# A change to a kernel

A Trainium2 kernel in raw Bass. Each change is traced through the code before it is run; then its result is given, and at the end why.

## The reference

~~~python
import numpy as np
import jax
import jax.numpy as jnp
def _softmax(x, axis=-1):
    return jax.nn.softmax(x, axis=axis)
def _gelu(x):
    return jax.nn.gelu(x, approximate=True)
def _silu(x):
    return jax.nn.silu(x)
def _sigmoid(x):
    return jax.nn.sigmoid(x)
def _layernorm(x, axis=-1, eps=1e-05):
    m = jnp.mean(x, axis=axis, keepdims=True)
    v = jnp.var(x, axis=axis, keepdims=True)
    return (x - m) / jnp.sqrt(v + eps)
def _scatter_add(tgt, idx, src, axis=0):
    return tgt.at[idx].add(src)
def _segment_sum(src, seg, n):
    return jax.ops.segment_sum(src, seg, n)
kernel_name = 'mk_macaron_d1_jaxref_r8_b718cc'
def setup_inputs(seed: int=0):
    np.random.seed(seed)
    _w = jnp.asarray
    def _L0_attn_setup():
        import jax, jax.numpy as jnp
        import numpy as np
        import math
        D_MODEL = 128
        N_HEADS = 16
        D_HEAD = D_MODEL // N_HEADS
        MAX_SEQ_LEN = 256
        BASE = 10000.0
        def _rope_tables(L):
            pos = jnp.arange(L, dtype=jnp.float32)[:, None]
            freqs = jnp.exp(-math.log(BASE) * jnp.arange(0, D_HEAD, 2, dtype=jnp.float32) / D_HEAD)
            angles = pos * freqs
            return (jnp.sin(angles), jnp.cos(angles))
        def _apply_rope(x, sin, cos):
            s = sin[None, :, None, :]
            c = cos[None, :, None, :]
            x_even, x_odd = (x[..., ::2], x[..., 1::2])
            rot_even = x_even * c - x_odd * s
            rot_odd = x_even * s + x_odd * c
            return jnp.stack([rot_even, rot_odd], axis=-1).reshape(x.shape)
        key = jax.random.key(seed)
        k0, k1, k2, k3, k4 = jax.random.split(key, 5)
        B, L = (2, 256)
        scale = 1.0 / math.sqrt(D_MODEL)
        return {'x': jax.random.normal(k0, (B, L, D_MODEL), dtype=jnp.float32), 'W_q': jax.random.normal(k1, (D_MODEL, D_MODEL), dtype=jnp.float32) * scale, 'W_k': jax.random.normal(k2, (D_MODEL, D_MODEL), dtype=jnp.float32) * scale, 'W_v': jax.random.normal(k3, (D_MODEL, D_MODEL), dtype=jnp.float32) * scale, 'W_o': jax.random.normal(k4, (D_MODEL, D_MODEL), dtype=jnp.float32) * scale}
    _L0_attn_in = _L0_attn_setup()
    def _L0_ffn_setup():
        import jax, jax.numpy as jnp
        import numpy as np
        B, S, H, F, E = (1, 256, 128, 256, 8)
        def _swiglu(x, wg, wu, wd):
            return jax.nn.silu(x @ wg.T) * (x @ wu.T) @ wd.T
        key = jax.random.key(seed)
        ks = jax.random.split(key, 8)
        sc = 1.0 / np.sqrt(H)
        scf = 1.0 / np.sqrt(F)
        return {'hidden_states': jax.random.normal(ks[0], (B, S, H), jnp.float32), 'gate_w': jax.random.normal(ks[1], (E, H), jnp.float32) * sc, 'shared_gate': jax.random.normal(ks[2], (F, H), jnp.float32) * sc, 'shared_up': jax.random.normal(ks[3], (F, H), jnp.float32) * sc, 'shared_down': jax.random.normal(ks[4], (H, F), jnp.float32) * scf, 'r_gate': jax.random.normal(ks[5], (E, F, H), jnp.float32) * sc, 'r_up': jax.random.normal(ks[6], (E, F, H), jnp.float32) * sc, 'r_down': jax.random.normal(ks[7], (E, H, F), jnp.float32) * scf}
    _L0_ffn_in = _L0_ffn_setup()
    _d = {'L0_attn_x': _L0_attn_in['x'], 'L0_attn_W_q': _L0_attn_in['W_q'], 'L0_attn_W_k': _L0_attn_in['W_k'], 'L0_attn_W_v': _L0_attn_in['W_v'], 'L0_attn_W_o': _L0_attn_in['W_o'], 'L0_ffn_gate_w': _L0_ffn_in['gate_w'], 'L0_ffn_shared_gate': _L0_ffn_in['shared_gate'], 'L0_ffn_shared_up': _L0_ffn_in['shared_up'], 'L0_ffn_shared_down': _L0_ffn_in['shared_down'], 'L0_ffn_r_gate': _L0_ffn_in['r_gate'], 'L0_ffn_r_up': _L0_ffn_in['r_up'], 'L0_ffn_r_down': _L0_ffn_in['r_down']}
    _x0 = _d['L0_attn_x']
    _d['L0_attn_x'] = jax.random.normal(jax.random.fold_in(jax.random.key(seed), 1), (8, 256, 128), dtype=_x0.dtype)
    del _x0
    return _d
def reference(L0_attn_x, L0_attn_W_q, L0_attn_W_k, L0_attn_W_v, L0_attn_W_o, L0_ffn_gate_w, L0_ffn_shared_gate, L0_ffn_shared_up, L0_ffn_shared_down, L0_ffn_r_gate, L0_ffn_r_up, L0_ffn_r_down):
    def _L0_attn_ref(x, W_q, W_k, W_v, W_o):
        import jax, jax.numpy as jnp
        import numpy as np
        import math
        D_MODEL = 128
        N_HEADS = 16
        D_HEAD = D_MODEL // N_HEADS
        MAX_SEQ_LEN = 256
        BASE = 10000.0
        def _rope_tables(L):
            pos = jnp.arange(L, dtype=jnp.float32)[:, None]
            freqs = jnp.exp(-math.log(BASE) * jnp.arange(0, D_HEAD, 2, dtype=jnp.float32) / D_HEAD)
            angles = pos * freqs
            return (jnp.sin(angles), jnp.cos(angles))
        def _apply_rope(x, sin, cos):
            s = sin[None, :, None, :]
            c = cos[None, :, None, :]
            x_even, x_odd = (x[..., ::2], x[..., 1::2])
            rot_even = x_even * c - x_odd * s
            rot_odd = x_even * s + x_odd * c
            return jnp.stack([rot_even, rot_odd], axis=-1).reshape(x.shape)
        B, L, _ = x.shape
        sin, cos = _rope_tables(L)
        q = (x @ W_q.T).reshape(B, L, N_HEADS, D_HEAD)
        k = (x @ W_k.T).reshape(B, L, N_HEADS, D_HEAD)
        v = (x @ W_v.T).reshape(B, L, N_HEADS, D_HEAD)
        q = _apply_rope(q, sin, cos)
        k = _apply_rope(k, sin, cos)
        scores = jnp.einsum('blhd,bshd->bhls', q, k) / math.sqrt(D_HEAD)
        weights = jax.nn.softmax(scores, axis=-1)
        out = jnp.einsum('bhls,bshd->blhd', weights, v).reshape(B, L, D_MODEL)
        return out @ W_o.T
    def _L0_ffn_ref(hidden_states, gate_w, shared_gate, shared_up, shared_down, r_gate, r_up, r_down):
        import jax, jax.numpy as jnp
        import numpy as np
        B, S, H, F, E = (1, 256, 128, 256, 8)
        def _swiglu(x, wg, wu, wd):
            return jax.nn.silu(x @ wg.T) * (x @ wu.T) @ wd.T
        b, s, h = hidden_states.shape
        x = hidden_states.reshape(-1, h)
        shared_out = _swiglu(x, shared_gate, shared_up, shared_down)
        logits = x @ gate_w.T
        top_id = jnp.argmax(logits, axis=-1)
        score = jax.nn.sigmoid(jnp.max(logits, axis=-1))
        xs = x * score[:, None]
        def body(acc, ws):
            wg, wu, wd, e = ws
            xe = jnp.where((top_id == e)[:, None], xs, 0.0)
            return (acc + _swiglu(xe, wg, wu, wd), None)
        acc0 = jnp.zeros_like(x)
        routed_out, _ = jax.lax.scan(body, acc0, (r_gate, r_up, r_down, jnp.arange(E)))
        return (shared_out + routed_out).reshape(b, s, h)
    x = L0_attn_x
    x = x + 0.5 * _L0_ffn_ref(_layernorm(x, axis=-1), L0_ffn_gate_w, L0_ffn_shared_gate, L0_ffn_shared_up, L0_ffn_shared_down, L0_ffn_r_gate, L0_ffn_r_up, L0_ffn_r_down)
    x = x + _L0_attn_ref(_layernorm(x, axis=-1), L0_attn_W_q, L0_attn_W_k, L0_attn_W_v, L0_attn_W_o)
    x = x + 0.5 * _L0_ffn_ref(_layernorm(x, axis=-1), L0_ffn_gate_w, L0_ffn_shared_gate, L0_ffn_shared_up, L0_ffn_shared_down, L0_ffn_r_gate, L0_ffn_r_up, L0_ffn_r_down)
    return x
_drawn_inputs = setup_inputs
def setup_inputs(seed=0):
    import zlib
    import numpy as np
    out = dict(_drawn_inputs(seed))
    spreads = {}
    factors = {}
    for name, (base, spread) in spreads.items():
        noise = np.random.default_rng([zlib.crc32(name.encode()), seed]).standard_normal(out[name].shape)
        drawn = base * np.exp(spread * noise) if base else spread * noise
        out[name] = jnp.asarray(drawn.astype(out[name].dtype))
    for name, factor in factors.items():
        out[name] = (out[name] * factor).astype(out[name].dtype)
    return out
~~~

## The kernel

This version passes the check below. Parts that the changes do not touch are left out, as marked.

~~~python
from contextlib import ExitStack
import concourse.bass as bass
from concourse import mybir
from concourse.alu_op_type import AluOpType as ALU
import numpy as np
ACT = mybir.ActivationFunctionType
AX = mybir.AxisListType
F32 = mybir.dt.float32
BF16 = mybir.dt.bfloat16
I32 = mybir.dt.int32
U32 = mybir.dt.uint32
P = 128
D = 128
B, L = 8, 256
H, DH = 16, 8
F = 256
E = 8
N = B * L
TILES = N // P
CHUNK = 4
CHUNKS = TILES // CHUNK
# ... lines 22 to 35 left out
QUADS = H // 4
def build(nc, x_in, wqkv_in, wo_in, wgate_in, shgu_in, shdn_in, rgu_in, rdn_in, tab_in, tabb_in, out):
    ctx = ExitStack()
    with ctx:
        def sb(name, shape, dt):
            return ctx.enter_context(nc.sbuf_tensor(name, shape, dt))
        def sem(name):
            return ctx.enter_context(nc.semaphore(name))
# ... lines 44 to 47 left out
        wo = sb("wo", [D, D], F32)
        wgate = sb("wgate", [D, E], F32)
        shgu = sb("shgu", [D, 2 * F], F32)
# ... lines 51 to 54 left out
        tabb = sb("tabb", [P, TABB_COLS], BF16)
# ... lines 56 to 69 left out
        identb = tabb[:, 0:P]
        upper = tabb[:, P:2 * P]
        onesb = tabb[:, 2 * P:3 * P]
# ... lines 73 to 123 left out
        parts = [sb(f"parts{u}", [P, 2, 2, 2, H // 2, KROWS], BF16) for u in range(2)]
        qkT = [sb(f"qkT{u}", [P, 2, 2, H // 4, L], BF16) for u in range(2)]
        vstage = sb("vstage", [P, 2, 2, D], F32)
        vx = [sb(f"vx{u}", [P, 2, H, 32], F32) for u in range(2)]
        negmax = sb("negmax", [P, 2, 2, H], F32)
        mrem = sb("mrem", [P, 2, H // 2], F32)
# ... lines 130 to 133 left out
        oT = sb("oT", [D, L], F32)
        bank = [ctx.enter_context(nc.psum_tensor(f"bank{i}", [P, 512], F32)) for i in range(8)]
        work, sbank, stbank, pvbank = bank[0:2], bank[2:4], bank[4:7], bank[7]
        gate_bank, up_bank, down_bank, rank_bank = bank[4:6], bank[6:8], bank[1], bank[2]
        gT_bank, gu_bank, hT_bank, ry_bank = bank[4:6], bank[6:8], bank[3], bank[2]
        logits_bank = ((bank[3], bank[7]), (bank[3], bank[0]))
# ... lines 140 to 143 left out
        def turned_bank(n, c):
            return bank[2 * n + c % 2]
        x_loaded = sems("x_loaded", CHUNKS)
# ... lines 147 to 150 left out
        xT_filled, xT_copied = sem("xT_filled"), sem("xT_copied")
# ... lines 152 to 163 left out
        uses = ["qkv0", "qkv1", "mb", "back", "oT", "wo", "ma", "xT"]
        lag = dict(qkv0=2, qkv1=2, back=-1, mb=0, oT=-1, wo=-1, ma=1, xT=3)
        filled = {n: sem("filled_" + n) for n in uses}
        emptied = {n: sem("emptied_" + n) for n in uses}
# ... lines 168 to 171 left out
        st_filled, exp_done, pv_done, pv_copied = sem("st_filled"), sem("exp_done"), sem("pv_done"), sem("pv_copied")
# ... lines 173 to 183 left out
        HH = H // 2
# ... lines 185 to 189 left out
        class Turn:
            def __init__(self, i):
                self.i, self.u, self.v = i, i % 2, 1 - i % 2
                has = lambda k: 0 <= i + k < B
                self.e, self.m, self.pr, self.nx, self.nx2, self.f = (has(k) for k in (0, 1, 2, 3, 4, -1))
            def unit(self, n):
                k = n + H - HH + AHEAD
                b, half, k = (self.i + k // H, k % H // HH, k % HH)
                return (b, half, k) if 0 <= b < B else None
            def early(self, late):
                c = self.i - late - (B - CHUNKS)
                return c if 0 <= c < CHUNKS - 1 else None
        def work_of(name):
            return work[uses.index(name) % 2]
        def st_bank(i, h):
            return (H * i + h) % 3
        def attention(turn):
            for i in range(-2, B + 1):
# ... lines 208 to 213 left out
        def _(sp):
            def turn_rows(b, half, t):
                u, s = b % 2, slice(t * P, (t + 1) * P)
                sp.wait_ge(part3, 2 * b + t + 1)
                if b >= 2:
                    sp.wait_ge(st_filled, H * (b - 2) + HH * (half + 1))
# ... lines 220 to 230 left out
            sp.dma_start(tabb[:], tabb_in).then_inc(tab_loaded, 16)
            sp.dma_start(wgate[:], wgate_in).then_inc(gate_loaded, 16)
            for c in range(1, CHUNKS):
                sp.dma_start(x[:, c * CHUNK:(c + 1) * CHUNK, :], xv[c]).then_inc(x_loaded[c], 16)
            sp.dma_start(shgu[:], shgu_in).then_inc(shw_loaded, 16)
# ... lines 236 to 241 left out
            sp.dma_start(wo[:], wo_in).then_inc(aw_loaded, 16)
            for n in range(2):
# ... lines 244 to 262 left out
                if n == 0:
                    attention_rows(range(1, B))
# ... lines 265 to 270 left out
        def _(pool):
# ... lines 272 to 276 left out
            def ffn_rstd(n, c):
                pool.wait_ge(ln_stats, n * CHUNKS + c + 1)
# ... lines 279 to 302 left out
            for c in range(CHUNKS):
# ... lines 304 to 308 left out
            for u in range(2):
                v5 = vx[u][:].rearrange("p t (f s g) c -> p (t f) s g c", f=2, s=2)
                for s_ in range(2):
                    g.memset(v5[:, :, s_, :, 16 + s_:17 + s_], 1.0).then_inc(consts_set, 1)
                for t in range(2):
                    g.memset(part_at(u, t, 1, slice(MCOL, MCOL + 3)), 1.0).then_inc(consts_set, 1)
            def turn(T, piece=None):
                i, u, v = T.i, T.u, T.v
                def split_max(b, half):
                    w, h0 = b % 2, half * HH
                    pool.wait_ge(s_reduced, H * b + HH * half + HH)
                    m = negmax[:, w, :, h0:h0 + HH]
                    mc = [parts[w][:, :, half, 0, :, MCOL + k] for k in range(3)]
                    st.link(g.tensor_copy(mc[0], m))
                    st.link(g.tensor_tensor(mrem[:], m, mc[0], ALU.subtract))
                    st.link(g.tensor_copy(mc[1], mrem[:]))
                    g.tensor_tensor(mc[2], mrem[:], mc[1], ALU.subtract).then_inc(m_split, 1)
                def clear_max_parts():
                    pool.wait_ge(filled["mb"], i + 1)
                    for t in range(2):
                        g.memset(part_at(u, t, 0, slice(MCOL, MCOL + 3)), 0.0)
                def rotate(t):
                    pool.wait_ge(roped, 2 * (i + 2) + t + 1)
                    g.tensor_tensor(rot[:, t, :], rc[:, t, :], rs[:, t, :], ALU.add).then_inc(rotated, 1)
                def remainder(t):
                    pool.wait_ge(part1, 2 * (i + 2) + t + 1)
                    for q in range(2):
                        cols = slice(q * D, (q + 1) * D)
                        ins = g.tensor_tensor(by_half(rem[:, t, cols]), by_half(rot[:, t, cols]), part_at(u, t, q, slice(2 * DH, 3 * DH)), ALU.subtract)
                    ins.then_inc(rem_ready, 1)
                def third(t):
                    pool.wait_ge(part2, 2 * (i + 2) + t + 1)
                    for q, at in ((0, 3), (1, 0)):
                        ins = g.tensor_tensor(
                            part_at(u, t, q, slice(at * DH, (at + 1) * DH)), by_half(rem[:, t, q * D:(q + 1) * D]),
                            part_at(u, t, q, slice(5 * DH, 6 * DH)), ALU.subtract)
                    ins.then_inc(part3, 1)
                def values(t):
                    vs = vstage[:, v, t, :].rearrange("p (f s g d) -> p f s g d", f=2, s=2, g=4)
                    vd = vx[v][:, t].rearrange("p (f s g) c -> p f s g c", f=2, s=2)
                    for k in range(2):
                        ins = g.tensor_copy(vd[:, :, k, :, k * DH:(k + 1) * DH], vs[:, :, k])
                    if t == 1:
                        ins.then_inc(vx_ready, 1)
                def inverse_std():
                    pool.wait_ge(a_stats, i + 4)
                    st.link(g.tensor_scalar_add(rstd2[:, v, :], meanvar2[:, v, :, 1], EPS))
                    g.tensor_tensor(rstd2[:, v, :], rstd2[:, v, :], neghalf[:, 0:2], ALU.pow).then_inc(a_rstd, 1)
                def normalise_rows(t):
                    pool.wait_ge(a_rstd, i + 4)
                    g.tensor_scalar(xn2[:, v, t, :], x[:, 2 * (i + 3) + t, :], meanvar2[:, v, t, 0:1], rstd2[:, v, t:t + 1],
                                    ALU.subtract, ALU.mult).then_inc(a_xn, 1)
# ... lines 361 to 367 stand in the diff
                    inverse_std()
                    return
                if i == -2:
                    return
                if i == -1:
                    rotate(0)
                    rotate(1)
                    remainder(0)
                    remainder(1)
                    third(0)
                    third(1)
                    spread_values()
                    split_max(0, 0)
                    inverse_std()
                    normalise_rows(0)
                    normalise_rows(1)
                    return
                if T.e:
                    split_max(i, 1)
                if T.pr:
                    rotate(0)
                    rotate(1)
                    clear_max_parts()
                if T.nx:
                    inverse_std()
                if T.pr:
                    remainder(0)
                if T.nx:
                    normalise_rows(0)
                if T.pr:
                    remainder(1)
                if T.nx:
                    normalise_rows(1)
                if T.pr:
                    third(0)
                if T.m:
                    split_max(i + 1, 0)
                if T.pr:
                    third(1)
                if T.m:
                    spread_values()
                if T.early(0) is not None:
                    ffn_rstd(1, T.early(0))
            def beside_routed(j):
                if j == 13:
                    turn(Turn(-3), "deviation")
                if j == 15:
                    turn(Turn(-2), "deviation")
            scatter_results(0)
            attention(turn)
            scatter(1, 0, range(BEFORE_RSTD))
            ffn_rstd(1, CHUNKS - 1)
# ... lines 420 to 423 left out
        def _(act):
            a = nc.scalar
            def copy_chunk(n, c):
                act.wait_ge(xT_filled, n * CHUNKS + c + 1)
                a.copy(xnT[:, c * 512:(c + 1) * 512], turned_bank(n, c)[:]).then_inc(xT_copied, 1)
# ... lines 429 to 435 left out
            def silu(n, c):
                act.wait_ge(sg_filled, n * CHUNKS + c + 1)
                if n * CHUNKS + c:
                    act.wait_ge(sh_ready, n * CHUNKS + c)
                for k in range(2):
                    ins = a.activation(sgate[:, k, :], gate_bank[k][:], ACT.Silu)
                    ins.then_inc(ssilu, 1)
            def ffn(n):
                if n == 0:
                    copy_chunk(n, 0)
                    copy_chunk(n, 1)
                    tanh(n, 0)
                    copy_chunk(n, 2)
                    copy_chunk(n, 3)
                    scale(n, 0, range(FIRST[0]))
                    tanh(n, 1)
                    silu(n, 0)
                    scale(n, 1, range(FIRST[0], 10))
                    silu(n, 1)
                    scale(n, 1, range(10, TILES))
                    silu(n, 2)
                else:
                    scale(n, 0, range(HELD, FIRST[1]))
                    silu(n, 1)
                    copy_chunk(n, CHUNKS - 1)
                    tanh(n, 1)
                    silu(n, 2)
                    scale(n, 1, range(FIRST[1], TILES))
                silu(n, 3)
                r = n * SLOT_TILES
                def copy_gT(j):
                    act.wait_ge(gT_filled, r + j + 1)
                    a.copy(xgT[:, j % 2, :], gT_bank[j % 2][:, 0:P]).then_inc(gT_copied, 1)
                def turn(j, u, has):
                    if has(1):
                        act.wait_ge(gu_filled, r + j + 2)
                        if r + j + 1 >= 2:
                            act.wait_ge(rh_ready, r + j)
                        a.activation(rsg[:, 1 - u, :], gu_bank[1 - u][:, 0:F], ACT.Silu).then_inc(rsilu, 1)
                    if has(3):
                        copy_gT(j + 3)
                    if has(0):
                        act.wait_ge(hT_filled, r + j + 1)
                        if r + j >= 2:
                            act.wait_ge(ry_filled, r + j - 1)
                        a.copy(rhT[:, u, :, :].rearrange("p k s -> p (k s)"), hT_bank[:, 0:2 * P]).then_inc(hT_copied, 1)
                    if n == 0 and j >= 21 and j < 23:
                        attention_turn(Turn(-2), j - 21)
                copy_gT(0)
                copy_gT(1)
                routed(turn)
            def attention_turn(T, piece=None):
                i, u, v = T.i, T.u, T.v
# ... lines 489 to 495 stand in the diff
                    act.wait_ge(filled[name], seq + 1)
                    a.copy(qkT[w][:, half, 0].rearrange("p r s -> p (r s)"), work_of(name)[:].bitcast(BF16)).then_inc(emptied[name], 1)
                def part(t, rows, src, into, ready, done):
                    act.wait_ge(ready, 2 * (i + 2) + t + 1)
                    if ready is rotated and i >= 0:
                        act.wait_ge(filled["mb"], i + 1)
                    for q in range(2):
                        part_of = by_half(src[:, t, q * D:(q + 1) * D])
                        dst = part_at(u, t, q, slice(0, MCOL)).rearrange("p f h (s d) -> p f h s d", s=6)[:, :, :, into[q], :]
                        ins = a.copy(dst, part_of.unsqueeze(3).to_broadcast([P, 2, HH, rows, DH]))
                    ins.then_inc(done, 1)
                def copy_turned():
                    act.wait_ge(filled["xT"], i + 4)
                    a.copy(xnT2[:, v, :], work_of("xT")[:, 0:L]).then_inc(emptied["xT"], 1)
                first = lambda t: part(t, 3, rot, (slice(0, 6, 2), slice(1, 4)), rotated, part1)
                second = lambda t: part(t, 2, rem, (slice(1, 6, 4), slice(4, 6)), rem_ready, part2)
                if piece is not None:
                    first(piece)
                    return
                if i == -2:
                    second(0)
                    second(1)
                    copy_turned()
                    return
                for n in range(H):
                    if T.e:
                        exponentials(n)
# ... lines 523 to 529 stand in the diff
                    if n == 4 and T.pr:
                        first(0)
                    if n == 6 and T.pr:
                        first(1)
                    if n == 7 and T.pr:
                        second(0)
                    if n == (8 if i == -1 else 9) and T.pr:
                        second(1)
                    if n == 8 and T.f:
                        act.wait_ge(filled["oT"], i)
# ... lines 540 to 546 stand in the diff
                    if i == B and n == 0:
                        a.activation(table_use[:, 2:3], neghalf[:, 0:1], ACT.Silu)
                        scale(1, 0, range(HELD))
            act.wait_ge(consts_set, 2)
            a.activation(table_use[:, 0:1], neghalf[:, 0:1], ACT.Silu)
            for u in range(2):
                a.copy(parts[u][:].bitcast(F32).rearrange("p t f q h c -> p (t f q h c)"), zero[:].to_broadcast([P, 2048])).then_inc(buffers_cleared, 1)
            ffn(0)
            attention(attention_turn)
            ffn(1)
        @block.vector
        def _(dve):
            v_ = nc.vector
            st = Steps(dve, dve_step)
            def normalise(o_, x_, mv, r_):
                return v_.tensor_scalar(o_, x_, mv, r_, ALU.subtract, ALU.mult)
            def moments(n, c):
                if n == 0:
                    dve.wait_ge(x_loaded[c], 16)
                else:
                    dve.wait_ge(emptied["wo"], 2 * c + 2)
                for i in range(c * CHUNK, (c + 1) * CHUNK):
                    ins = v_.bn_stats(stats[:, i, :], x[:, i, :])
                st.link(ins)
                for i in range(c * CHUNK, (c + 1) * CHUNK):
                    ins = v_.bn_aggr(meanvar[:, i, :], stats[:, i, :])
                ins.then_inc(ln_stats, 1)
            def normalise_chunk(n, c):
                dve.wait_ge(ln_rstd, n * CHUNKS + c + 1)
                for i in range(c * CHUNK, (c + 1) * CHUNK):
                    ins = normalise(xn[:, i, :], x[:, i, :], meanvar[:, i, 0:1], rstd[:, i:i + 1])
                    ins.then_inc(xn_ready, 1)
            def copy_chunk(n, c):
                dve.wait_ge(xT_filled, n * CHUNKS + c + 1)
                v_.tensor_copy(xnT[:, c * 512:(c + 1) * 512], turned_bank(n, c)[:]).then_inc(xT_copied, 1)
            def choose(n, b):
                s = STEP[n][b]
                w = s.stop - s.start
                dve.wait_ge(lg_filled, 2 * n + b + 1)
                lg = logits_of(n, b).rearrange("p (i e) -> p i e", e=E)
                lg_all = lambda a_: a_[:, s].unsqueeze(2).to_broadcast([P, w, E])
                v_.tensor_reduce(top[:, s], lg, AX.X, ALU.max).then_inc(top_ready, 1)
                dve.wait_ge(top_ready, 2 * n + b + 1)
                st.link(v_.tensor_tensor(is_top[:, s, :], lg, lg_all(top), ALU.is_equal))
                em8 = eminus8.unsqueeze(1).to_broadcast([P, w, E])
                st.link(v_.tensor_tensor(is_top[:, s, :], is_top[:, s, :], em8, ALU.mult))
                st.link(v_.tensor_reduce(first_top[:, s], is_top[:, s, :], AX.X, ALU.min))
                st.link(v_.tensor_tensor(onehot[:, s, :], em8, lg_all(first_top), ALU.is_equal))
                v_.tensor_copy(onehotb[:, s, :], onehot[:, s, :]).then_inc(onehot_ready, 1)
            def weigh(n, b):
                s = STEP[n][b]
                dve.wait_ge(tanh_ready, 2 * n + b + 1)
                v_.tensor_scalar(score[:, s], tanh_half[:, s], 0.5, 0.5, ALU.mult, ALU.add).then_inc(score_ready, 1)
# ... lines 600 to 638 left out
            def shared_hidden(n, c):
                k0 = n * CHUNKS + c
# ... lines 641 to 647 left out
            def ffn(n):
                def shared_add(c):
                    dve.wait_ge(sy_filled, n * CHUNKS + c + 1)
# ... lines 651 to 670 left out
                else:
                    moments(n, CHUNKS - 1)
                    normalise_chunk(n, CHUNKS - 1)
# ... lines 674 to 678 left out
                for c in range(2, CHUNKS):
# ... lines 680 to 683 left out
                shared_add(CHUNKS - 1)
# ... lines 685 to 700 left out
            def add_experts(n, k):
                i0, i1 = PIECES[k]
                if i0 == 0:
                    dve.wait_ge(sy_added, CHUNKS * (n + 1))
# ... lines 705 to 707 left out
            def turn(T, piece=None):
                i, u, v = T.i, T.u, T.v
                def copy_queries(name):
                    w, seq, half = (u, i, 1) if name == "mb" else (v, i + 1, 0)
                    dve.wait_ge(filled[name], seq + 1)
                    v_.tensor_copy(qkT[w][:, half, 0].rearrange("p r s -> p (r s)"), work_of(name)[:].bitcast(BF16)).then_inc(emptied[name], 1)
                def maxima(b, half, k):
                    w, h0 = b % 2, half * HH
                    dve.wait_ge(s_filled, H * b + HH * half + k + 1)
                    v_.tensor_reduce(negmax[:, w, :, h0 + k], sbank[(h0 + k) % 2][:].rearrange("p (t s) -> p t s", t=2),
                                     AX.X, ALU.max, negate=True).then_inc(s_reduced, 1)
                def rope(t):
# ... lines 720 to 728 left out
                    v_.tensor_tensor(heads(rc[:, t, :]), heads(qk), cos[:, t, :].unsqueeze(1).to_broadcast([P, 2 * H, DH]), ALU.mult)
                    for odd in range(2):
                        ins = v_.tensor_tensor(pairs(rs[:, t, :])[:, :, :, odd], pairs(qk)[:, :, :, 1 - odd],
                                               sn[:, :, odd].unsqueeze(1).to_broadcast([P, 2 * H, DH // 2]), ALU.mult)
# ... lines 733 to 735 left out
                    v_.tensor_copy(vstage[:, u, t, :], bk[:, 2 * D:3 * D]).then_inc(emptied[name], 1)
# ... lines 737 to 746 left out
                def divide():
# ... lines 748 to 756 left out
                    ins.then_inc(emptied["back"], 1)
# ... lines 758 to 762 left out
                def add_attention():
                    dve.wait_ge(filled["wo"], i)
                    v_.tensor_tensor(tile(2 * (i - 1), 2), work_of("wo")[:, 0:L], tile(2 * (i - 1), 2), ALU.add).then_inc(emptied["wo"], 1)
                def copy_turned():
                    dve.wait_ge(filled["xT"], i + 4)
                    v_.tensor_copy(xnT2[:, v, :], work_of("xT")[:, 0:L]).then_inc(emptied["xT"], 1)
# ... lines 769 to 815 left out
                for n in range(H):
# ... lines 817 to 822 left out
                    if n == (4 if i == B - 1 else 10) and T.early(1) is not None:
                        normalise_chunk(1, T.early(1))
                    if i == B - 1 and n == 4:
                        copy_chunk(1, 0)
                        copy_chunk(1, 1)
                    if i == B - 1 and n == 6:
                        copy_chunk(1, 2)
                    if i == B - 1 and n == 9:
                        choose(1, 0)
                    if i == B - 1 and n == 13:
# ... lines 833 to 843 left out
                    if n == (4 if i == B else 7) and T.f:
                        divide()
                    if i == B and n == 5:
# ... lines 847 to 884 left out
        def _(pe):
            t_ = nc.tensor
            def mm(o_, l, r, start=True, stop=True, **k):
                return t_.matmul(o_, l, r, start=start, stop=stop, **k)
            def turn_chunk(n, c):
                pe.wait_ge(xn_ready, (n * CHUNKS + c + 1) * CHUNK)
                if c >= 2:
                    pe.wait_ge(xT_copied, n * CHUNKS + c - 1)
# ... lines 893 to 895 left out
            def logits(n, c):
                if n == 0 and c == 0:
                    pe.wait_ge(gate_loaded, 16)
                pe.wait_ge(xT_copied, n * CHUNKS + c + 1 + (n == 1 and c == 0))
                b = int(c * CHUNK >= FIRST[n])
                for i in range(c * CHUNK, (c + 1) * CHUNK):
                    at = (i - STEP[n][b].start) * E
                    ins = mm(logits_of(n, b)[:, at:at + E], xnT[:, i * P:(i + 1) * P], wgate[:])
                if (c + 1) * CHUNK == STEP[n][b].stop:
                    ins.then_inc(lg_filled, 1)
            def count(n, b):
# ... lines 907 to 911 left out
                mm(rank[:, s.start * E:s.stop * E], upper, oh[:, s, :].rearrange("p i e -> p (i e)"), start=(b == 0), stop=False, skip_group_check=True)
                for i in range(s.start, s.stop):
                    w = TILES - i
                    ins = mm(rank[:, (i + 1) * E:].rearrange("p (i e) -> p i e", e=E), onesb,
                             oh[:, i:i + 1, :].to_broadcast([P, w, E]), start=False, stop=(i == s.stop - 1), skip_group_check=True)
                ins.then_inc(rank_filled, 1)
            def shared_gate(n, c, halves=range(2)):
                k0 = n * CHUNKS + c
                if k0:
                    pe.wait_ge(ssilu, 2 * k0)
                for k in halves:
                    ins = mm(gate_bank[k][:], shgu[:, k * P:(k + 1) * P], xnT[:, c * 512:(c + 1) * 512])
                if k:
                    ins.then_inc(sg_filled, 1)
            def shared_up(n, c):
                k0 = n * CHUNKS + c
                if k0:
                    pe.wait_ge(sh_ready, k0)
                for k in range(2):
                    mm(up_bank[k][:], shgu[:, F + k * P:F + (k + 1) * P], xnT[:, c * 512:(c + 1) * 512]).then_inc(su_filled, 1)
            def shared_down(n, c):
                k0 = n * CHUNKS + c
# ... lines 934 to 936 left out
                for i in range(CHUNK):
                    for k in range(2):
                        ins = mm(down_bank[:, i * P:(i + 1) * P], sh[:, c % 2, k, i * P:(i + 1) * P], shdn[:, k, :],
                                 start=(k == 0), stop=(k == 1))
                ins.then_inc(sy_filled, 1)
            def ffn(n):
# ... lines 943 to 962 left out
                else:
                    shared_gate(n, 1)
                    shared_up(n, 1)
                    pe.wait_ge(emptied["wo"], B)
                    shared_down(n, 0)
                    turn_chunk(n, CHUNKS - 1)
                    logits(n, CHUNKS - 1)
# ... lines 970 to 991 left out
                def turn(j, u, has):
                    if has(1):
# ... lines 994 to 996 left out
                        mm(gu_bank[1 - u][:], xgT[:, 1 - u, :], rgu[:, bass.ds(experts[j + 1] * (2 * F), 2 * F)]).then_inc(gu_filled, 1)
# ... lines 998 to 1006 left out
                    if has(-1):
                        v = 1 - u
                        pe.wait_ge(hT_copied, r + j)
                        if r + j >= 2:
                            pe.wait_ge(ys_ready, r + j - 1)
                        for k in range(2):
                            ins = mm(ry_bank[:, 0:D], rhT[:, v, k, :], rdn[:, bass.ds(experts[j - 1] * (2 * D) + k * D, D)], start=(k == 0), stop=(k == 1))
                        ins.then_inc(ry_filled, 1)
                    if n == 0 and j == 18:
                        pe.wait_ge(sy_added, CHUNKS)
                        attention_turn(Turn(-3), "rows")
                    if n == 0 and j == 19:
                        pe.wait_ge(aw_loaded, 32)
                        attention_turn(Turn(-2), "project")
                turn_g(0)
                turn_g(1)
                routed(turn)
            def attention_turn(T, piece=None):
                i, u, v = T.i, T.u, T.v
                def work_bank(name):
                    at = uses.index(name)
                    for back in range(2, 3 * len(uses), 2):
                        before_ = uses[(at - back) % len(uses)]
                        seq = i - (back - at + len(uses) - 1) // len(uses) + lag[before_]
                        if 0 <= seq < B:
                            pe.wait_ge(emptied[before_], seq + 1)
                            break
                    return work_of(name)
                def turn_parts(name):
                    w, half = (u, 1) if name == "mb" else (v, 0)
                    to = work_bank(name)[:].bitcast(BF16)
                    for pair in range(4):
                        for t in range(2):
                            at = (2 * pair + t) * P
                            ins = t_.transpose(to[:, at:at + P], parts[w][:, t, half, 0, 2 * pair:2 * pair + 2, :].rearrange("p a c -> p (a c)"), identb)
                    ins.then_inc(filled[name], 1)
                def scores(b, half, k):
                    at = H * b + HH * half + k
                    if k == 0:
                        pe.wait_ge(qk_turned[half][b % 2], 32 * (b // 2 + 1))
                    if at >= 2:
                        pe.wait_ge(s_reduced, at - 1)
                def score_part(b, half, k, t):
                    rows, at = slice(k % 2 * KROWS, (k % 2 + 1) * KROWS), H * b + HH * half + k
                    ins = mm(sbank[at % 2][:, t * L:(t + 1) * L], qkT[b % 2][rows, half, 0, k // 2, t * P:(t + 1) * P], qkT[b % 2][rows, half, 1, k // 2, :])
                    if t:
                        ins.then_inc(s_filled, 1)
                def scores_t(h):
                    if h % HH == 0:
                        pe.wait_ge(emptied[("ma", "mb")[h // HH]], i + 1)
                    if H * i + h >= 3:
                        pe.wait_ge(exp_done, H * i + h - 2)
                def score_t_part(h, k):
                    rows, half, r = slice(h % 2 * KROWS, (h % 2 + 1) * KROWS), h // HH, h % HH // 2
# ... lines 1061 to 1079 stand in the diff
                        pe.wait_ge(emptied["xT"], i + 3)
                    mm(w[:, 0:3 * D], xnT2[:, u, t * P:(t + 1) * P], wqkv[:]).then_inc(filled[f"qkv{t}"], 1)
                def turn_back():
                    w = work_bank("back")
                    pe.wait_ge(pv_copied, i)
                    for c in range(4):
                        ins = t_.transpose(w[:, c * P:(c + 1) * P], pvs[:, c % 2, (c // 2) * P:(c // 2 + 1) * P], ident)
                    ins.then_inc(filled["back"], 1)
                def turn_out():
                    w = work_bank("oT")
                    pe.wait_ge(emptied["back"], i)
                    for t in range(2):
                        ins = t_.transpose(w[:, t * P:(t + 1) * P], oatt[:, t, :], ident)
                    ins.then_inc(filled["oT"], 1)
                def project_out():
                    w = work_bank("wo")
                    pe.wait_ge(emptied["oT"], i)
                    for t in range(2):
                        ins = mm(w[:, t * P:(t + 1) * P], oT[:, t * P:(t + 1) * P], wo[:])
                    ins.then_inc(filled["wo"], 1)
                def turn_normalised():
                    w = work_bank("xT")
                    pe.wait_ge(a_xn, 2 * (i + 3) + 2)
                    for t in range(2):
                        ins = t_.transpose(w[:, t * P:(t + 1) * P], xn2[:, v, t, :], ident)
                    ins.then_inc(filled["xT"], 1)
                if piece == "rows":
                    turn_normalised()
                    return
                if piece == "project":
                    project(0)
                    project(1)
                    return
                if i == -2:
                    turn_normalised()
                    return
                if i == -1:
                    project(0)
                    project(1)
                for n in range(H):
                    unit = T.unit(n)
                    if unit:
                        scores(*unit)
                        score_part(*unit, 0)
                    if T.e:
                        scores_t(n)
                        score_t_part(n, 0)
                    if unit:
                        score_part(*unit, 1)
                    if T.e:
                        score_t_part(n, 1)
                    if i == B - 1 and n == 4:
                        for c in range(2):
                            pe.wait_ge(s_reduced, H * B)
                            turn_chunk(1, c)
                    if i == B - 1 and n == 6:
                        turn_chunk(1, 2)
                    if i == B - 1 and n in (7, 8, 9):
                        logits(1, n - 7)
                    if i == B - 1 and n == 13:
                        count(1, 0)
                    if i == B and n == 4:
                        pe.wait_ge(exp_done, H * B)
                        shared_gate(1, 0)
# ... lines 1144 to 1160 stand in the diff
                        turn_out()
                    if n == 11 and T.f:
                        project_out()
# ... lines 1164 to 1170 stand in the diff
            for s_ in (gT_copied, rh_ready, hT_copied, ys_ready):
                pe.wait_ge(s_, SLOT_TILES)
            attention(attention_turn)
            ffn(1)
TAB_COLS = P + 4 * DH + 4 * E + 2 * E * E + E + SLOT_TILES + TILES + SLOT_TILES
TABB_COLS = 3 * P
def tables():
    f = np.float32
    freqs = np.exp((-np.log(10000.0)).astype(f) * np.arange(0, DH, 2, dtype=f) / f(DH)).astype(f)
    angle = (np.arange(L, dtype=f)[:, None] * freqs).astype(f)
    by_tile = lambda a: a.reshape(2, P, DH).transpose(1, 0, 2).reshape(P, 2 * DH)
    cos = by_tile(np.repeat(np.cos(angle), 2, axis=1))
    sin = by_tile(np.stack([-np.sin(angle), np.sin(angle)], axis=-1))
    row = lambda a: np.tile(np.asarray(a, f).reshape(1, -1), (P, 1))
    ones = np.ones((E, E))
    tab = np.concatenate([np.eye(P, dtype=f), cos, sin, row([np.arange(1, 17) * P, np.arange(16) * P + 1]),
                          row(P * np.concatenate([np.triu(ones, 1), np.tril(ones, -1)], axis=1)), row(np.arange(E) - E),
                          row(np.arange(SLOT_TILES) * P), np.arange(N, dtype=f).reshape(P, TILES), N + np.arange(SLOT_TILES * P, dtype=f).reshape(-1, P).T], axis=1)
    tabb = np.concatenate([np.eye(P), np.triu(np.ones((P, P)), 1), np.ones((P, P))], axis=1)
    return np.ascontiguousarray(tab, f), tabb
def kernel(L0_attn_x, L0_attn_W_q, L0_attn_W_k, L0_attn_W_v, L0_attn_W_o, L0_ffn_gate_w, L0_ffn_shared_gate,
           L0_ffn_shared_up, L0_ffn_shared_down, L0_ffn_r_gate, L0_ffn_r_up, L0_ffn_r_down):
    import ml_dtypes
    import concourse.bacc as bacc
    from concourse.bass_utils import run_bass_kernel_spmd as run
    tab, tabb = tables()
    cols = lambda *a: np.concatenate([np.transpose(w) for w in a], axis=1)
    two = np.concatenate([np.transpose(L0_ffn_r_gate, (2, 0, 1)), np.transpose(L0_ffn_r_up, (2, 0, 1))], axis=2)
    arrays = {
        "x": np.reshape(np.transpose(np.reshape(L0_attn_x, (TILES, P, D)), (1, 0, 2)), (P, TILES * D)),
        "wqkv": cols(L0_attn_W_q, L0_attn_W_k, L0_attn_W_v),
        "wo": np.transpose(L0_attn_W_o),
        "wgate": np.transpose(L0_ffn_gate_w),
        "shgu": cols(L0_ffn_shared_gate, L0_ffn_shared_up),
        "shdn": np.transpose(np.reshape(np.transpose(L0_ffn_shared_down), (2, P, D)), (1, 0, 2)),
        "rgu": np.reshape(two, (D, E * 2 * F)),
        "rdn": np.reshape(np.transpose(np.reshape(L0_ffn_r_down, (E, D, 2, P)), (3, 0, 2, 1)), (P, E * 2 * D)),
        "tab": tab,
        "tabb": tabb.astype(ml_dtypes.bfloat16),
    }
    arrays = {k: np.ascontiguousarray(v) for k, v in arrays.items()}
    nc = bacc.Bacc("TRN2", target_bir_lowering=False, num_devices=1)
    aps = [nc.dram_tensor("in_" + k, v.shape, mybir.dt.from_np(v.dtype), kind="ExternalInput").ap() for k, v in arrays.items()]
    out = nc.dram_tensor("out_x", (P, TILES * D), F32, kind="ExternalOutput").ap()
    build(nc, *aps, out)
    r = run(nc, [{"in_" + k: v for k, v in arrays.items()}], core_ids=[0])
    return np.reshape(np.transpose(np.reshape(r.results[0]["out_x"], (P, TILES, D)), (1, 0, 2)), (B, L, D))
~~~

## The check

Each version is built for the chip and then run in the instruction-level simulator with its race detector on. The run must end, and the outputs must be finite and agree with the reference within bounds. A version can fail by a data race, a semaphore race, a deadlock, NaN or inf, wrong values, a read of memory that it has not written, or a refusal by the build. The simulator fills memory that was never written with NaN and refuses most reads of bytes that still belong to an earlier tile.

## Change 1, to the kernel above

~~~diff
--- before.py
+++ after.py
@@ -361,7 +361,7 @@
                 def spread_values():
                     pool.wait_ge(emptied["qkv1"], i + 2)
                     if i >= 1:
-                        pool.wait_ge(pv_done, 8 * i)
+                        pool.wait_ge(pv_done, 4 * i)
                     values(0)
                     values(1)
                 if piece == "deviation":
@@ -489,7 +489,7 @@
                 def exponentials(h):
                     act.wait_ge(st_filled, 16 * i + h + 1)
                     if i >= 1 or h >= 8:
-                        act.wait_ge(pv_done, 8 * i + h // 2 - 3)
+                        act.wait_ge(pv_done, 4 * i + (h // 4 - 1))
                     a.activation(probs[:, h % 8, :], stbank[st_bank(i, h)][:], ACT.Exp, scale=float(DH) ** -0.5).then_inc(exp_done, 1)
                 def copy_queries(name):
                     w, seq, half = (u, i, 1) if name == "mb" else (v, i + 1, 0)
@@ -523,7 +523,7 @@
                     if i == -1 and n == 10:
                         a.activation(table_use[:, 1:2], neghalf[:, 0:1], ACT.Exp)
                     if n == 2 and T.f:
-                        act.wait_ge(pv_done, 8 * i)
+                        act.wait_ge(pv_done, 4 * i)
                         a.copy(pvs[:].rearrange("p f s -> p (f s)"), pvbank[:]).then_inc(pv_copied, 1)
                     if i == B and n == 4:
                         silu(1, 0)
@@ -540,7 +540,7 @@
                         a.copy(oT[:], work_of("oT")[:, 0:L]).then_inc(emptied["oT"], 1)
                     if n == 12 and T.m:
                         copy_queries("ma")
-                    if n == 13 and T.nx and i >= 0:
+                    if n == 14 and T.nx and i >= 0:
                         copy_turned()
                     if i == B - 1 and n == 11:
                         tanh(1, 0)
@@ -1061,19 +1061,30 @@
                     ins = mm(stbank[st_bank(i, h)][:, k * L:(k + 1) * L], qkT[u][rows, half, 1, r, k * P:(k + 1) * P], qkT[u][rows, half, 0, r, :])
                     if k:
                         ins.then_inc(st_filled, 1)
-                def values(b, m):
-                    if m == 0:
+                def values(b, k):
+                    if k == 0:
                         pe.wait_ge(vx_ready, b + 1)
                         if b >= 1:
                             pe.wait_ge(pv_copied, b)
-                    pe.wait_ge(exp_done, H * b + 2 * m + 2)
-                    f_, s2 = m // 4, m // 2 % 2
+                    pe.wait_ge(exp_done, H * b + 4 * k + 4)
+                    f_, s2 = k // 2, k % 2
                     for c in range(2):
-                        for h in (2 * m, 2 * m + 1):
-                            g = h % 4
+                        for g in range(4):
+                            h = 4 * k + g
                             ins = mm(pvbank[32 * g:32 * g + 32, f_ * L:(f_ + 1) * L], vx[b % 2][:, c, h, :],
                                      probs[:, h % 8, c * L:(c + 1) * L], start=(s2 == 0 and c == 0), stop=(s2 == 1 and c == 1))
                     ins.then_inc(pv_done, 1)
+                def unread(n):
+                    if n < 7:
+                        to = work[1]
+                        pe.wait_ge(emptied["wo"], i - 1)
+                    elif n < 10:
+                        to = bank[2]
+                        pe.wait_ge(xT_copied, CHUNKS + 3)
+                    else:
+                        to = work[0]
+                        pe.wait_ge(emptied["oT"], i)
+                    mm(to[:], onesb, shgu[:].bitcast(BF16)[:, 0:512])
                 def project(t):
                     w = work_bank(f"qkv{t}")
                     if t == 0:
@@ -1144,17 +1155,17 @@
                     if i == B and n == 6:
                         pe.wait_ge(pv_copied, B)
                         shared_up(1, 0)
-                    if n in (0, 2) and T.f:
-                        values(i - 1, 6 + n // 2)
+                    if n == 2 and T.f:
+                        values(i - 1, 3)
                     if n in (1, 3) and T.pr and i >= 0:
                         project(n // 2)
                     if n == 5 and T.e:
                         pe.wait_ge(m_split, 2 * i + 2)
                         turn_parts("mb")
-                    if n == 6 and T.e:
-                        values(i, 0)
-                    if n in (6, 8, 10, 12, 14) and T.e:
-                        values(i, n // 2 - 2)
+                    if n in (6, 10, 14) and T.e:
+                        values(i, n // 4 - 1)
+                    if i == B - 1 and n >= 3 and n != 7:
+                        unread(n)
                     if n == (4 if i == B else 7) and T.f:
                         turn_back()
                     if n == 9 and T.f:
@@ -1164,7 +1175,7 @@
                     if n == 13 and T.m:
                         pe.wait_ge(m_split, 2 * (i + 1) + 1)
                         turn_parts("ma")
-                    if n == (15 if i == -1 else 14) and T.nx:
+                    if n == 15 and T.nx:
                         turn_normalised()
             expert_regs = [pe.alloc_register(f"expert{k}") for k in range(SLOT_TILES)]
             ffn(0)
~~~

### Trace

1. The hunks, in the diff's order.
- Pool `spread_values`: the `pv_done` wait goes from 8i to 4i; it guards `vx[v]`.
- ACT `exponentials`: the wait becomes `4 * i + (h // 4 - 1)`; it guards `probs[:, h % 8]`.
- ACT copy of `pvbank` into `pvs`: the wait becomes 4i.
- ACT `copy_turned` moves from n=13 to n=14.
- PE `values(b, k)` handles four heads per call with one `pv_done` increment, and new `unread(n)` writes `work[1]`, `bank[2]` or `work[0]`.
- PE call sites: `values` at n=2, 6, 10, 14, and `unread` in turn B-1 at n=3..15 except 7.
- PE `turn_normalised` sits at n=15 in every turn that has it.

2. Does the new `pv_done` count cover slot reuse in `probs`? Each batch now gives four increments. Exp h of batch i overwrites the slot of global head 16i+h-8, which is in group (16i+h-8)//4. Its completion count is 4i + h//4 - 1.
- i=0, h=8 needs 1.
- i=0, h=12 needs 2.
- i=1, h=0 needs 3.
- i=1, h=4 needs 4.
- i=7, h=15 needs 30.
The new formula gives each of these. The increment is attached to the last of the eight matmuls, and the Trainium skill says matmuls complete in program order, so the four quadrants are covered.

3. Do ACT and PE wait on each other through these counts?
- In turn i, exp 8 needs 4i+1, from `values(i, 0)` at PE n=6. That call needs `exp_done` 16i+4, and `scores_t(6)` needs 16i+4 as well.
- Exp 12 needs 4i+2, from PE n=10, which needs 16i+8.
- `values(i, 2)` at n=14 needs 16i+12, and `scores_t(14)` needs the same.
- In the next turn exp 0 needs 4i+3, available since n=14, and exp 4 needs 4i+4, from PE n=2, which needs 16i+16.
Every exponential demanded precedes the one being held, so no cycle appears in these lines.

4. `pvbank` and `vx`. `values(i-1, 3)` runs at n=2, ACT copies after `pv_done` 4i at n=2, and `values(i, 0)` at n=6 waits `pv_copied` i. With f_=k//2 and s2=k%2, start falls on k=0 and k=2 at c=0, on separate 256-column halves. The k=2 start clears bits of the whole bank in its quadrant. The first half is complete by then, since k=1 carried its stop, and cleared bits leave data. In `spread_values` at turn i, `vx[v]` belonged to batch i-1, so 4i is the full count. Left-out lines might also wait on `pv_done`; the printed waits are all converted.

5. `copy_turned` at ACT n=14 waits `filled["xT"]` i+4, which PE raises at n=15. Can PE reach n=15? `scores_t(15)` needs `exp_done` 16i+13, and ACT has issued exponentials through 14 by then. `turn_normalised` needs `a_xn`, from Pool after `remainder(1)`, which needs `part1` from ACT n=6. It also needs `emptied["wo"]` i from DVE, whose slot is left out. The one-step offset between ACT and PE is the old one (13 against 14), and the exponential margin still holds. `copy_queries("ma")` at ACT n=12 waits for PE n=13, whose `scores_t(13)` needs 16i+11, also met.

6. `unread`, banks at i=7.
- n=3..6 write `work[1]` after `emptied["wo"]` 6, which is turn 6's `add_attention`. `qkv1` needs i+2<8 and `xT` needs i+3<8, so neither has written that bank since. `turn_back` at n=7 rewrites all 512 columns on the same engine.
- n=8, 9 write `bank[2]` after `xT_copied` 7. Four increments come from the first FFN and three from DVE copies of chunks 0, 1, 2, so chunk 2's reader is done. The scores' readers are done through `pe.wait_ge(s_reduced, H * B)`.
- n=10..15 write `work[0]` after `emptied["oT"]` 7, the copy in turn 7. `mb` was emptied earlier, and `ma` is absent since i+1=8.
No bank reader is left unordered in the printed lines.

7. Could these writes corrupt a later reader or block PE? `count(1, 0)` at n=13 uses a rank bank whose assignment is left out. If it is `rank_bank`, bank[2], its first matmul has start=True, clearing bits over the bank, so later matmuls overwrite stale columns. `logits(1, 0..2)` go to bank[3] or, for b=1, bank[0]; `choose(1, 0)` at DVE n=9 waits for the first group, which PE closes by n=9, and bank[0] is for the next. If FIRST[1] is 12, chunks 0 to 2 are all b=0. FIRST itself is left out. For blocking, `xT_copied` 7 comes from DVE n=6, and `logits(1, 2)` needs it anyway; `emptied["oT"]` 7 comes from ACT n=8 after PE n=9, and `unread` first asks at n=10.

8. Are the operands of `mm(to[:], onesb, shgu[:].bitcast(BF16)[:, 0:512])` legal? `onesb` is [128,128] bf16. `shgu` is [128, 512] fp32, so the bitcast is [128, 1024] bf16 and the slice is 512 columns. The output is 512 fp32, one 2 KiB bank. `shgu` was loaded for the first FFN. Shape, dtype and residence are fine.

9. What values does that bitcast carry? Columns 0..511 are the halves of fp32 weights 0..255 of `shared_gate`. The high halves are ordinary bf16 weights. The low halves are the low 16 mantissa bits: read as bf16, bits 14..7 become the exponent. The weights are `normal * sc` with sc = 1/sqrt(128), not a power of two, so those bits are practically random. An exponent field of all ones has chance 1/256. There are 128*256 = 32768 low halves, hence about 128 NaN or infinite elements, and each low-half column has chance about 1-(255/256)^128, near 40 percent, of holding one. Other elements lie near 1e38, so sums can overflow too.

10. Does anything close that? `onesb` is all ones, so every row of `to` receives the column sum, NaN included. Steps 6 and 7 show nobody consumes it, so the outputs stay finite. Yet the matmul reads NaN and writes NaN to PSUM at turn 7, n=3, on every schedule. The check counts NaN or inf as a failure of its own, on the way as well as in outputs. The Trainium skill does not say how a simulator treats NaN in a PSUM result nobody reads, so this is certain in fact but uncertain in consequence.

11. Weighing. The regrouped `pv_done` arithmetic, the moved transpose and the bank waits close. The remaining fault is the non-finite junk of step 9, first met at `unread(3)` in turn 7. The forecast is NaN or inf on the way, with a considerable chance of a pass if only consumed values and outputs are examined.

Verdict before the run: it produces NaN or inf (chance of passing: 42 in 100).

### Result

The version produced NaN or inf.

~~~text
NonfiniteError: shgu has 132 nan elements, 0.201416015625%
~~~

## Trying a fix

Step 9 found it. The message's 132 NaN elements of `shgu` are 0.2014 percent of the 128 by 512 = 65536 that `unread` reads, near the predicted 128. The repair needs a finite bf16 operand of equal width; `onesb`, repeated four times, supplies one.

~~~diff
--- before.py
+++ after.py
@@ -1085,5 +1085,5 @@
                         to = work[0]
                         pe.wait_ge(emptied["oT"], i)
-                    mm(to[:], onesb, shgu[:].bitcast(BF16)[:, 0:512])
+                    mm(to[:].rearrange("p (a c) -> p a c", a=4), onesb, onesb.unsqueeze(1).to_broadcast([P, 4, P]))
                 def project(t):
                     w = work_bank(f"qkv{t}")
~~~

Each product is now 128 everywhere, finite, over the same 512 columns and bank, with waits unchanged. `tabb` is constant after its load and `onesb` is already used by `count`. The new risk is the zero-step moving pattern, which `count` uses in a like form. The bank reuse late in turn 7 and in turn 8, which the stop may have hidden, remains to be exercised, though its waits close in the trace. Chance of passing: 87 in 100.

The patched version passed the check.

The pass confirms that the non-finite operand was the only thing this check rejected; the patched version was not run on a chip. The patch cures the fault: `unread` reads finite data and still fills all 512 columns of each bank behind the same waits. No call or width of the change is given up. `tabb`'s other blocks, `identb` and `upper`, are finite operands that would also have served.

## Why change 1 failed

The deciding rule is that a non-finite matmul operand fails the check even when its product is unused; it comes from the message. Before the change no printed line read `shgu` as bf16: the FFN matmuls take it as the F32 it is declared. In the printed code nothing reads the product before a later write replaces it, so a chip's outputs should be unharmed (not run on a chip).

The trace in hindsight. Steps 9 and 10 decided it: step 9 estimated the count of bad elements, and step 10 saw that the check counts them "on the way as well as in outputs".

Step 1 is false in "at n=15 in every turn that has it": turn -2 and the "rows" piece call `turn_normalised()` outside the loop over n.

Step 9 is false in "Other elements lie near 1e38": with a random exponent field the low halves spread over nearly the whole bf16 range, and only a small share are that large.

Step 10's doubt about a PSUM result nobody reads does not arise here, since the message names the operand. The regrouping and waits of steps 2 to 7 are unchanged in the patched version, which passes. Steps 4, 5 and 7 left doubts on unprinted lines (other `pv_done` waits, the `emptied["wo"]` slot, `FIRST`); the pass shows no failure there under this check.

To carry over. When a throwaway matmul borrows a buffer through a bitcast from fp32 to bf16, work out what the low halves hold: about one in 256 random patterns is NaN or infinite, and this checker rejects the read even if the product is never used.
